# A change to a kernel

A Trainium2 kernel in raw Bass for eight cores. Each change is traced through the code before it is run; then its result is given, and at the end why.

## The inputs

From the reference program:

~~~python
kernel_name = 'mk_seq_preln_d1_jaxref_2048_6dfbfe'
def setup_inputs(seed: int = 0):
    np.random.seed(seed)
    _w = jnp.asarray
    def _L0_attn_setup():
        import jax, jax.numpy as jnp
        import numpy as np
        IN_FEATURES = 2048
        HEAD_NUM = 64
        D = IN_FEATURES // HEAD_NUM
        SCALE = float(np.sqrt(D))
        key = jax.random.key(seed)
        ks = jax.random.split(key, 9)
        F = IN_FEATURES
        x = jax.random.normal(ks[0], (4, 1024, F), dtype=jnp.float32)
        w = lambda k: jax.random.normal(k, (F, F), dtype=jnp.float32) * 0.02
        b = lambda k: jax.random.normal(k, (F,), dtype=jnp.float32) * 0.01
        return {'x': x, 'Wq': w(ks[1]), 'bq': b(ks[2]), 'Wk': w(ks[3]), 'bk': b(ks[4]), 'Wv': w(ks[5]), 'bv': b(ks[6]), 'Wo': w(ks[7]), 'bo': b(ks[8])}
    _L0_attn_in = _L0_attn_setup()
    def _L0_ffn_setup():
        import jax, jax.numpy as jnp
        import numpy as np
        DIM = 2048
        HID = 5632
        ZERO_POINT = 128.0
        def _qlinear(x, wq, scale):
            W = (wq.astype(jnp.float32) - ZERO_POINT) * scale[:, None]
            return jnp.einsum('bsd,hd->bsh', x, W)
        key = jax.random.key(seed)
        ks = jax.random.split(key, 7)
        B, S = (4, 2048)
        sg = jax.random.uniform(ks[1], (HID,)) * (0.02 / np.sqrt(DIM)) + 0.0001
        su = jax.random.uniform(ks[3], (HID,)) * (0.02 / np.sqrt(DIM)) + 0.0001
        sd = jax.random.uniform(ks[5], (DIM,)) * (0.02 / np.sqrt(HID)) + 0.0001
        return {'x': jax.random.normal(ks[0], (B, S, DIM), dtype=jnp.float32), 'wq_gate': jax.random.randint(ks[2], (HID, DIM), 0, 256, dtype=jnp.int32), 's_gate': sg, 'wq_up': jax.random.randint(ks[4], (HID, DIM), 0, 256, dtype=jnp.int32), 's_up': su, 'wq_down': jax.random.randint(ks[6], (DIM, HID), 0, 256, dtype=jnp.int32), 's_down': sd}
    _L0_ffn_in = _L0_ffn_setup()
    _d = {
        "L0_attn_x": _L0_attn_in["x"],
        "L0_attn_Wq": _L0_attn_in["Wq"],
        "L0_attn_bq": _L0_attn_in["bq"],
        "L0_attn_Wk": _L0_attn_in["Wk"],
        "L0_attn_bk": _L0_attn_in["bk"],
        "L0_attn_Wv": _L0_attn_in["Wv"],
        "L0_attn_bv": _L0_attn_in["bv"],
        "L0_attn_Wo": _L0_attn_in["Wo"],
        "L0_attn_bo": _L0_attn_in["bo"],
        "L0_ffn_wq_gate": _L0_ffn_in["wq_gate"],
        "L0_ffn_s_gate": _L0_ffn_in["s_gate"],
        "L0_ffn_wq_up": _L0_ffn_in["wq_up"],
        "L0_ffn_s_up": _L0_ffn_in["s_up"],
        "L0_ffn_wq_down": _L0_ffn_in["wq_down"],
        "L0_ffn_s_down": _L0_ffn_in["s_down"],
    }
    _x0 = _d["L0_attn_x"]
    _d["L0_attn_x"] = jax.random.normal(jax.random.fold_in(jax.random.key(seed), 1), (2, 4096, 2048), dtype=_x0.dtype)
    del _x0
    return _d
~~~

## The kernel

This version passes the check below. Parts that the changes do not touch are left out, as marked.

~~~python
import math
from contextlib import ExitStack
import numpy as np
import concourse.bass as bass
import concourse.mybir as mybir
from concourse.bass_utils import run_bass_kernel_spmd
F32 = mybir.dt.float32
BF16 = mybir.dt.bfloat16
I32 = mybir.dt.int32
AF = mybir.ActivationFunctionType
ALU = mybir.AluOpType
AX = mybir.AxisListType
D = 2048
HID = 5632
NP = 16
TB = 4096
TO = 1024
INVS = 1.0 / math.sqrt(32.0)
EPS = 1e-5
NHC = 44
GRP = 8
GROUPS = [list(range(g0, min(g0 + GRP, NHC))) for g0 in range(0, NHC, GRP)]
NB = [3, 3, 2, 2, 3, 3, 3, 2, 2, 3, 3, 3]
B0 = [sum(NB[:j]) for j in range(12)]
PIECE = [16, 16, 8, 8, 16, 16, 16, 8, 8, 16, 8, 8]
VISITS = [(ps // 2, ps % 2, j) for ps in range(2 * NP) for j in range(12)]
NVIS = len(VISITS)
AHEAD = 6
STAGE_A = {n: [] for n in range(33)}
for tg in range(7):
    STAGE_A[4 * tg + 4].append(("k", 0, tg))
    STAGE_A[4 * tg + 5].append(("v", 0, tg))
    if tg < 2:
        STAGE_A[4 * tg + 6].append(("q", 0, tg))
    elif tg < 5:
        STAGE_A[4 * tg + 6].append(("k", 1, tg - 2))
STAGE_A[19].append(("n", 0, 2))
STAGE_A[27].append(("n", 0, 0))
STAGE_A[32] = [("k", 0, 7), ("v", 0, 7), ("k", 1, 3), ("n", 0, 1), ("k", 1, 4), ("k", 1, 5)]
RING = [it for n in range(33) for it in STAGE_A[n]]
NA = len(RING)
RING += [it for p in range(1, NP)
         for it in [("k", p, g) for g in range(8)] + [("q", p, g) for g in range(2)] + [("v", p, g) for g in range(8)]
         if not (p == 1 and it[0] == "k" and it[2] < AHEAD)]
IDX = {it: r for r, it in enumerate(RING)}
NR = len(RING)
MADE = [sum(1 for it in RING[:r + 1] if it[0] != "n") for r in range(NR)]
V_NUM = {it: i for i, it in enumerate([it for it in RING if it[0] == "v"])}
PIECES = []
_r, _m = NA, 0
for _v in range(NVIS):
    if _r < NR:
        PIECES.append((_r, _m, _m + PIECE[_v % 12]))
        _m += PIECE[_v % 12]
        if _m == 16:
            _r, _m = _r + 1, 0
    else:
        PIECES.append(None)
assert _r == NR
def ends(v):
    return PIECES[v][0] if v >= 0 and PIECES[v] and PIECES[v][2] == 16 else None
UNIT_AT = {(0, 2): 0, (0, 7): 1, (1, 2): 2}
def unit_in(v):
    p, h, j = VISITS[v]
    return UNIT_AT.get((h, j)) if p < NP - 1 else None
UNITS = [sum(1 for v in range(V) if unit_in(v) is not None) for V in range(NVIS + 1)]
OUTS = {}
_o, _m = 0, 0
for _v in range(NVIS - 24, NVIS):
    if _o < 16:
        _m1 = min(15, _m + PIECE[_v % 12])
        OUTS[_v] = (_o, _m, _m1)
        _o, _m = (_o + 1, 0) if _m1 == 15 else (_o, _m1)
assert _o == 16
def scored(p, block):
    j = max(i for i in range(12) if B0[i] <= block)
    return (2 * p + 1) * 12 + j + 1
def build():
    nc = bass.Bass("TRN2", target_bir_lowering=False, dynamic_dma_scratch_size=2048)
    xb = nc.dram_tensor("xb", [TB, D], F32, kind="ExternalInput")
    wq = nc.dram_tensor("wq", [16, 128, D], F32, kind="ExternalInput")
    wk = nc.dram_tensor("wk", [16, 128, D], F32, kind="ExternalInput")
    wv = nc.dram_tensor("wv", [16, 128, D], F32, kind="ExternalInput")
    wo = nc.dram_tensor("wo", [2, 128, 8, D], F32, kind="ExternalInput")
    bq = nc.dram_tensor("bq", [128, 16], F32, kind="ExternalInput")
    bk = nc.dram_tensor("bk", [128, 16], F32, kind="ExternalInput")
    bv = nc.dram_tensor("bv", [128, 16], F32, kind="ExternalInput")
    bo = nc.dram_tensor("bo", [D], F32, kind="ExternalInput")
    wg = nc.dram_tensor("wg", [NHC, 128, D], I32, kind="ExternalInput")
    wu = nc.dram_tensor("wu", [NHC, 128, D], I32, kind="ExternalInput")
    wd = nc.dram_tensor("wd", [NHC, 128, D], I32, kind="ExternalInput")
    sg = nc.dram_tensor("sg", [128, NHC], F32, kind="ExternalInput")
    su = nc.dram_tensor("su", [128, NHC], F32, kind="ExternalInput")
    sd = nc.dram_tensor("sd", [D], F32, kind="ExternalInput")
    out = nc.dram_tensor("out", [TO, D], F32, kind="ExternalOutput")
    featsD = nc.dram_tensor("featsD", [16, 128, TO], BF16)
    woD = nc.dram_tensor("woD", [2, 128, 8, D], BF16)
    normD = nc.dram_tensor("normD", [NP, 128, 2], F32)
    off = [2176]
    def alloc(name, shape, dtype, at=None):
        a = off[0] if at is None else at
        t = nc.alloc_sbuf_tensor_at(name, shape, dtype, offset=a)
        if at is None:
            per = mybir.dt.size(dtype)
            for s in shape[1:]:
                per *= s
            off[0] = a + ((per + 31) // 32) * 32
        return t
# ... lines 109 to 129 left out
    L = 4736
    lnxT = alloc("lnxT", [128, 32 * D], BF16, at=L)
    S = L + 131072
# ... lines 133 to 138 left out
    wqb = alloc("wqb", [128, D], BF16, at=S + 45056)
    vt = [alloc("vt%d" % i, [128, 512], BF16, at=a) for i, a in enumerate((S + 49152, S + 50176))]
    sq = alloc("sq", [128, D], BF16, at=S + 51200)
    T = S + 55296
    ptA = [alloc("ptA0", [128, 1536], BF16, at=T), alloc("ptA1", [128, 1536], BF16, at=T + 3072)]
    ptB = [alloc("ptB0", [128, 1536], BF16, at=T + 6144), alloc("ptB1", [128, 1536], BF16, at=T + 9216)]
    acc = alloc("acc", [128, 6 * 512], F32, at=T + 12288)
    tot = alloc("tot", [128, 1024], F32, at=T + 24576)
# ... lines 147 to 153 left out
    xn = [alloc("xn0", [128, D], BF16, at=S + 28672), alloc("xn1", [128, D], BF16, at=T + 33792)]
    res = alloc("res", [128, 8 * D], F32, at=L)
    featsT = alloc("featsT", [128, 16 * TO], BF16, at=L + 65536)
    wob = [alloc("wob0", [128, 16 * TO], BF16, at=L + 98304), alloc("wob1", [128, 16 * TO], BF16, at=S)]
    wol = alloc("wol", [128, TO], BF16, at=S + 90112)
    bob = alloc("bob", [128, D], F32, at=S + 40960)
    ln2st = [alloc("ln2st0", [128, D], BF16, at=S + 73728), alloc("ln2st1", [128, D], BF16, at=S + 77824)]
    ln2xT = alloc("ln2xT", [128, 16 * TO], BF16, at=L + 98304)
    gub = alloc("gub", [128, GRP * TO], BF16, at=L + 65536)
    wdbA = alloc("wdbA", [128, 4 * D], BF16, at=L + 81920)
    wdbB = alloc("wdbB", [128, 4 * D], BF16, at=S)
    wgi = [alloc("wgi0", [128, D], I32, at=S + 32768), alloc("wgi1", [128, D], I32, at=S + 16384)]
    wui = [alloc("wui0", [128, D], I32, at=S + 65536), alloc("wui1", [128, D], I32, at=S + 24576)]
    wdi = alloc("wdi", [128, D], I32, at=S + 81920)
    wgb = alloc("wgb", [128, D], BF16, at=S + 49152)
    wub = alloc("wub", [128, D], BF16, at=S + 53248)
    sdb = alloc("sdb", [128, D], F32, at=S + 57344)
    gsil = alloc("gsil", [128, TO], BF16, at=S + 90112)
    assert S + 92160 <= 229344
    PSA = nc.alloc_psum_tensor("PSA", [128, 4096], F32)
    def bkf(b, n=1):
        return PSA[:, b * 512:(b + n) * 512]
    def bkb(b):
        return PSA[:, b * 512:(b + 1) * 512].bitcast(BF16)
    lnx = lnxT.ap().rearrange("p (t f) -> p t f", f=D)
    acc3 = acc.ap().rearrange("p (a s q) -> p a s q", s=3, q=512)
    tot2 = tot.ap().rearrange("p (a q) -> p a q", q=512)
    nb4 = nbc.ap().rearrange("p (i a r c) -> p c a i r", a=2, r=16, c=2)
    ln2v = ln2xT.ap().rearrange("p (f t) -> p f t", t=TO)
    ctx = ExitStack()
    def sem(name):
        return ctx.enter_context(nc.semaphore(name))
    g_set, d_set, v_set = sem("g_set"), sem("d_set"), sem("v_set")
    d_x = [sem("d_x%d" % i) for i in range(4)]
    v_st, s_sc, g_nx, t_tr, s_tr = sem("v_st"), sem("s_sc"), sem("g_nx"), sem("t_tr"), sem("s_tr")
    d_wk, d_wk1, d_wq, d_wv = sem("d_wk"), sem("d_wk1"), sem("d_wq"), sem("d_wv")
    t_pr, v_pr, s_pr, d_v = sem("t_pr"), sem("v_pr"), sem("s_pr"), [sem("d_v%d" % i) for i in range(3)]
    g_sq, t_n, v_n, v_km, d_nm, v_kq, s_bd, v_bd = (sem("g_sq"), sem("t_n"), sem("v_n"), sem("v_km"),
                                                    sem("d_nm"), sem("v_kq"), sem("s_bd"), sem("v_bd"))
    t_sa, t_sb, s_xa, s_xb, t_av = sem("t_sa"), sem("t_sb"), sem("s_xa"), sem("s_xb"), sem("t_av")
    v_sm, v_tot, t_dn, s_avs, s_ln, s_rd = (sem("v_sm"), sem("v_tot"), sem("t_dn"), sem("s_avs"),
                                            sem("s_ln"), sem("s_rd"))
    v_ft, d_ft = sem("v_ft"), [sem("d_ft0"), sem("d_ft1")]
    d_wc, d_res, d_fl, d_wo, d_bo, g_bo = (sem("d_wc"), [sem("d_res%d" % i) for i in range(8)],
                                           [sem("d_fl%d" % i) for i in range(3)],
                                           [sem("d_wo%d" % i) for i in range(3)], sem("d_bo"), sem("g_bo"))
    t_op, v_op, t_or, v_or, t_om, v_oe = (sem("t_op"), sem("v_op"), sem("t_or"), sem("v_or"), sem("t_om"),
                                          sem("v_oe"))
    d_sd, v_l2, s_l2, s_lx2, t_l2, s_l2c = (sem("d_sd"), sem("v_l2"), sem("s_l2"), sem("s_lx2"),
                                            sem("t_l2"), sem("s_l2c"))
    d_ff = [sem("d_ff0"), sem("d_ff1")]
    s_dg, s_du, v_dd, t_g, t_u, s_si, v_gu = (sem("s_dg"), sem("s_du"), sem("v_dd"), sem("t_g"),
                                              sem("t_u"), sem("s_si"), sem("v_gu"))
    t_dw, v_de, d_out = sem("t_dw"), sem("v_de"), sem("d_out")
    def weights(kind, p):
        return {"k": wk1 if p == 1 else wkb, "q": wqb, "v": wvb}[kind]
    def loaded(kind, p):
        if kind == "k":
            return (d_wk1, 16) if p == 1 else (d_wk, 16 * max(p, 1))
        return (d_wq if kind == "q" else d_wv), 16 * (p + 1)
    def copied(it):
        r = IDX[it]
        return (v_pr, r + 1) if r < NA else (s_pr, r + 1 - NA)
    def pool(g):
        for tile, val in ((identb[:, :], 0.0), (ones64[:, :], 1.0), (ones32[:, :], 0.0), (epst[:, :], EPS),
                          (n128[:, :], -128.0), (nmax[:, :], 0.0)):
            g.memset(tile, val).then_inc(g_set, 1)
        g.wait_ge(g_set, 6)
        g.affine_select(out=identb[:, :], in_=identb[:, :], compare_op=ALU.not_equal, fill=1.0, base=0,
                        pattern=[[-1, 128]], channel_multiplier=1).then_inc(g_set, 1)
        g.wait_ge(g_set, 7)
        g.memset(ones32[0:64, 0:16], 1.0).then_inc(g_set, 1)
        g.wait_ge(g_set, 8)
        g.memset(ones32[64:128, 16:32], 1.0).then_inc(g_set, 1)
        g.dma_start(out=wkb[:, :], in_=wk[0][:, :]).then_inc(d_wk, 16)
        g.dma_start(out=wvb[:, :], in_=wv[0][:, :]).then_inc(d_wv, 16)
        g.dma_start(out=wqb[:, :], in_=wq[0][:, :]).then_inc(d_wq, 16)
        g.dma_start(out=wk1[:, :], in_=wk[1][:, :]).then_inc(d_wk1, 16)
        def square(p, unit, i):
            if i == 0 and (p or unit != 2):
                g.wait_ge(t_n, 3 * p + unit if p else {0: 1, 1: 2}[unit])
            g.wait_ge(*copied(("q", p, i) if unit == 2 else ("k", p, 4 * unit + i)))
            src = qc[p % 2] if unit == 2 else kc[p % 2]
            c0 = i * 512 if unit == 2 else (4 * unit + i) * 512
            g.tensor_tensor(out=sq[:, i * 512:(i + 1) * 512], in0=src[:, c0:c0 + 512],
                            in1=src[:, c0:c0 + 512], op=ALU.mult).then_inc(g_sq, 1)
        for n in range(32):
            g.wait_ge(s_sc, 3 * n + 3)
            if n >= 2:
                g.wait_ge(t_tr, 2 * (n - 1))
            g.tensor_scalar(out=xn[n % 2][:, :], in0=xst[n % 4][:, :], scalar1=rstd[n % 2][:, :],
                            scalar2=shft[n % 2][:, :], op0=ALU.mult, op1=ALU.add).then_inc(g_nx, 1)
            if n == 15:
                square(0, 2, 0)
                square(0, 2, 1)
            if n == 19:
                g.wait_ge(t_pr, MADE[IDX[("q", 0, 1)]])
                g.dma_start(out=wqb[:, :], in_=wq[1][:, :]).then_inc(d_wq, 16)
            if n == 21:
                for i in range(4):
                    square(0, 0, i)
        for i in range(4):
            square(0, 1, i)
        g.wait_ge(t_pr, MADE[IDX[("v", 0, 7)]])
        g.dma_start(out=wvb[:, :], in_=wv[1][:, :]).then_inc(d_wv, 16)
        for V, (p, h, j) in enumerate(VISITS):
            ps = V // 12
            if h == 0 and p < NP - 1:
                if j in (0, 1):
                    square(p + 1, 0, 2 * j)
                    square(p + 1, 0, 2 * j + 1)
                elif j in (4, 5):
                    square(p + 1, 1, 2 * (j - 4))
                    square(p + 1, 1, 2 * (j - 4) + 1)
                elif j == 9:
                    square(p + 1, 2, 0)
                    square(p + 1, 2, 1)
                if j == 3 and p < NP - 2:
                    g.wait_ge(t_pr, MADE[IDX[("k", p + 1, 7)]])
                    g.dma_start(out=wkb[:, :], in_=wk[p + 2][:, :]).then_inc(d_wk, 16)
            if h == 1 and p < NP - 2:
                if j == 0:
                    g.wait_ge(t_pr, MADE[IDX[("q", p + 1, 1)]])
                    g.dma_start(out=wqb[:, :], in_=wq[p + 2][:, :]).then_inc(d_wq, 16)
                if j == 6:
                    g.wait_ge(t_pr, MADE[IDX[("v", p + 1, 7)]])
                    g.dma_start(out=wvb[:, :], in_=wv[p + 2][:, :]).then_inc(d_wv, 16)
            if h == 1 and j == 5:
                g.dma_start(out=woD[p // 8][:, p % 8, :], in_=wo[p // 8][:, p % 8, :]).then_inc(d_wc, 16)
            if p == NP - 2 and h == 1 and j == 5:
                g.wait_ge(t_pr, MADE[-1])
                g.dma_start(out=bob[:, :], in_=bo.ap().unsqueeze(0).partition_broadcast(128)).then_inc(d_bo, 16)
        g.wait_ge(d_bo, 16)
        for i in range(8):
            g.wait_ge(d_res[i], 16)
            g.tensor_tensor(out=res[:, i * D:(i + 1) * D], in0=res[:, i * D:(i + 1) * D], in1=bob[:, :],
                            op=ALU.add).then_inc(g_bo, 1)
        g.wait_ge(v_ft, 32)
        g.dma_start(out=sdb[:, :], in_=sd.ap().unsqueeze(0).partition_broadcast(128)).then_inc(d_sd, 16)
    def sync(e):
        e.dma_start(out=bqr[:, :], in_=bq[:, :]).then_inc(d_set, 16)
        e.dma_start(out=bks[:, :], in_=bk[:, :]).then_inc(d_set, 16)
        e.dma_start(out=bvs[:, :], in_=bv[:, :]).then_inc(d_set, 16)
        e.dma_start(out=sgc[:, :], in_=sg[:, :]).then_inc(d_set, 16)
        e.dma_start(out=suc[:, :], in_=su[:, :]).then_inc(d_set, 16)
        def values(it):
            _, p, tg = it
            n = V_NUM[it]
            e.wait_ge(*copied(it))
            if p >= 2 and tg == 0:
                e.wait_ge(t_av, 24 * (p - 1))
            if p == 1 and tg == 0:
                e.wait_ge(t_pr, MADE[IDX[("k", 1, 7)]])
            e.dma_start_transpose(out=vc[p % 2][:, tg * 512:(tg + 1) * 512].rearrange("p (c f) -> p c f", f=128),
                                  in_=vt[n % 3][:, :]).then_inc(d_v[n % 3], 16)
        def bound(p):
            e.wait_ge(v_km, p + 1)
            if p:
                e.wait_ge(v_n, 3 * p)
            e.dma_start(out=normD[p][:, :], in_=nmax[:, 2:4]).then_inc(d_nm, 16)
            e.wait_ge(d_nm, 32 * p + 16)
            e.dma_start(out=nbc[:, :], in_=normD[p].rearrange("r c -> (r c)").unsqueeze(0).partition_broadcast(128)
                        ).then_inc(d_nm, 16)
        for n in range(33):
            if n < 32:
                if n >= 4:
                    e.wait_ge(g_nx, n - 3)
                e.dma_start(out=xst[n % 4][:, :], in_=xb[n * 128:(n + 1) * 128, :]).then_inc(d_x[n % 4], 16)
            for it in STAGE_A[max(n - 6, 0)] if n < 32 else sum((STAGE_A[m] for m in range(26, 33)), []):
                if it[0] == "v":
                    values(it)
        bound(0)
        for V, (p, h, j) in enumerate(VISITS):
            r = ends(V - 1)
            if r is not None and RING[r][0] == "v":
                values(RING[r])
            if h == 1 and j == 4 and p < NP - 1:
                bound(p + 1)
            ps = V // 12
            if j == 6 and ps:
                q = ps - 1
                e.wait_ge(v_ft, ps)
                if q // 2 < NP - 1:
                    e.dma_start(out=featsD[q // 2][:, (q % 2) * 512:(q % 2 + 1) * 512],
                                in_=ft[q % 2][:, :]).then_inc(d_ft[q % 2], 16)
            if p == NP - 2 and h == 1 and j == 5:
                e.wait_ge(t_pr, MADE[-1])
                e.wait_ge(d_wc, 16 * 16)
                e.dma_start(out=wob[0][:, :], in_=woD[0].rearrange("r c x -> r (c x)")).then_inc(d_wo[0], 16)
            if p == NP - 2 and h == 1 and j == 7:
                e.wait_ge(d_ft[0], 16 * 15)
                for q in range(NP - 1):
                    e.dma_start(out=featsT[:, q * TO:q * TO + 512], in_=featsD[q][:, 0:512]).then_inc(d_fl[0], 16)
                for i in range(4):
                    e.dma_start(out=res[:, i * D:(i + 1) * D], in_=xb[i * 128:(i + 1) * 128, :]).then_inc(d_res[i], 16)
            if p == NP - 1 and h == 0:
                if j == 0:
# ... lines 351 to 354 left out
                if j == 7:
# ... lines 356 to 358 left out
                    for i in range(4, 8):
                        e.dma_start(out=res[:, i * D:(i + 1) * D], in_=xb[i * 128:(i + 1) * 128, :]).then_inc(d_res[i], 16)
                    e.dma_start(out=wol[:, :], in_=woD[0][:, 7, 1024:2048]).then_inc(d_wo[1], 16)
                    for c in (0, 8):
                        e.dma_start(out=wob[1][:, c * TO:(c + 4) * TO], in_=woD[1][:, c // 2:c // 2 + 2, :].rearrange(
                            "r c x -> r (c x)")).then_inc(d_wo[1], 16)
        e.wait_ge(t_av, NVIS)
        for c in (4, 12):
            e.dma_start(out=wob[1][:, c * TO:(c + 4) * TO], in_=woD[1][:, c // 2:c // 2 + 2, :].rearrange(
                "r c x -> r (c x)")).then_inc(d_wo[2], 16)
        e.wait_ge(v_ft, 32)
        e.wait_ge(g_bo, 8)
        for hc in range(NHC):
            if hc == 1:
# ... lines 373 to 382 left out
        for i in range(8):
            e.wait_ge(v_de, 16 * (len(GROUPS) - 1) + 2 * i + 2)
            e.dma_start(out=out[i * 128:(i + 1) * 128, :], in_=res[:, i * D:(i + 1) * D]).then_inc(d_out, 16)
        e.wait_ge(d_out, 16 * 8)
    def tensor(t):
        def group(r, m0, m1, bank):
            kind, p, tg = RING[r]
            w = weights(kind, p)
            for m in range(m0, m1):
                i = t.matmul(bkf(bank), w[:, m * 128:(m + 1) * 128],
                             lnx[:, 4 * tg:4 * tg + 4, m * 128:(m + 1) * 128], start=(m == 0), stop=(m == 15))
            if m1 == 16:
                i.then_inc(t_pr, 1)
        def unit(p, u, bank, done):
            n = 2 if u == 2 else 4
            for i in range(n):
                k = t.matmul(PSA[32 * i:32 * i + 32, bank * 512:(bank + 1) * 512], ones32[:, :],
                             sq[:, i * 512:(i + 1) * 512], start=True, stop=True)
            k.then_inc(done, 1)
# ... lines 402 to 404 left out
        for n in range(33):
# ... lines 406 to 415 left out
            for it in STAGE_A[n]:
                if r >= 4:
                    t.wait_ge(v_pr, r - 3)
                if it[0] == "n":
                    t.wait_ge(g_sq, squares[it[2]])
                    unit(0, it[2], 4 + r % 4, t_n)
                else:
                    kind, p, tg = it
                    t.wait_ge(*loaded(kind, p))
# ... lines 425 to 428 left out
        def weighted(V):
            p, h, j = VISITS[V]
            if j == 0 and V:
                t.wait_ge(s_avs, V // 12)
            if h == 0:
                for back in (2, 1, 0):
                    n = V_NUM[("v", p, (B0[j] + NB[j] - 1) // 4)] - back
                    if n >= 0:
                        t.wait_ge(d_v[n % 3], 16 * (n // 3 + 1))
            for s in range(NB[j]):
                b = B0[j] + s
                t.matmul(PSA[0:64, 3072:3584], vc[p % 2][:, b * 128:b * 128 + 64],
                         ptA[V % 2][:, s * 512:(s + 1) * 512], start=(b == 0), stop=(b == 31))
                k = t.matmul(PSA[64:128, 3072:3584], vc[p % 2][:, b * 128 + 64:(b + 1) * 128],
                             ptB[V % 2][:, s * 512:(s + 1) * 512], start=(b == 0), stop=(b == 31))
            k.then_inc(t_av, 1)
        def denominators(ps):
            t.wait_ge(v_tot, 2 * ps + 2)
            if ps:
                t.wait_ge(s_ln, ps)
            t.matmul(PSA[0:64, 1024:1536], ones64[:, :], tot[:, 0:512], start=True, stop=True)
            t.matmul(PSA[64:128, 1024:1536], ones64[:, :], tot[:, 512:1024], start=True, stop=True).then_inc(t_dn, 1)
        def out_part(o, m0, m1):
            tt, cb = o // 2, o % 2
            if m0 == 0:
                if o:
                    t.wait_ge(v_op, o)
                else:
                    t.wait_ge(*copied(RING[-1]))
                    t.wait_ge(d_wo[0], 16)
# ... lines 459 to 466 left out
            if m1 == NP - 1:
                k.then_inc(t_op, 1)
        for V, (p, h, j) in enumerate(VISITS):
            if V:
                t.wait_ge(s_xb, V)
            if j == 4 and V > 12:
                t.wait_ge(s_ln, V // 12)
            if j in (4, 9) and UNITS[V]:
                t.wait_ge(v_n, UNITS[V])
            if h == 0 and j == 0 and p:
                t.wait_ge(*copied(("q", p, 1)))
            for s in range(NB[j]):
                b = B0[j] + s
                ka = t.matmul(bkf(s), kc[p % 2][0:64, b * 128:(b + 1) * 128],
                              qc[p % 2][0:64, h * 512:(h + 1) * 512], start=True, stop=True)
                kb = t.matmul(bkf(3 + s), kc[p % 2][64:128, b * 128:(b + 1) * 128],
                              qc[p % 2][64:128, h * 512:(h + 1) * 512], start=True, stop=True)
                if s == NB[j] - 1:
                    ka.then_inc(t_sa, 1)
                    kb.then_inc(t_sb, 1)
# ... lines 487 to 500 left out
            if V in OUTS:
                out_part(*OUTS[V])
        t.wait_ge(s_xb, NVIS)
        weighted(NVIS - 1)
        denominators(2 * NP - 1)
        def turn(tt):
            t.wait_ge(s_lx2, tt + 1)
            for b in range(2):
                if tt:
                    t.wait_ge(s_l2c, 2 * tt - 1 + b)
                for i in range(8):
                    fi = 8 * b + i
                    k = t.transpose(bkb(6 + b)[:, i * 128:(i + 1) * 128],
                                    ln2st[tt % 2][:, fi * 128:(fi + 1) * 128], identb[:, :])
                k.then_inc(t_l2, 1)
        def last_pair(tt):
            if tt:
                t.wait_ge(v_or, tt)
            fi = NP - 1
            for nh in range(2):
                k = t.matmul(bkf(4 + nh), featsT[:, fi * TO + tt * 128:fi * TO + (tt + 1) * 128],
                             wol[:, nh * 512:(nh + 1) * 512], start=True, stop=True)
            k.then_inc(t_or, 1)
        def second_half(tt, quarters):
            for fi in quarters:
                for nh in range(2):
                    k = t.matmul(bkf(2 * (tt % 2) + nh), featsT[:, fi * TO + tt * 128:fi * TO + (tt + 1) * 128],
                                 wob[1][:, fi * TO + nh * 512:fi * TO + (nh + 1) * 512],
                                 start=(fi == 0), stop=(fi == 15))
            return k
# ... lines 531 to 549 left out
        for nh in range(2):
            if nh:
                turn(6)
                turn(7)
                t.wait_ge(s_l2c, 16)
            for w, s_w, dst, t_w in ((wgb, s_dg, 0, t_g), (wub, s_du, 2, t_u)):
                t.wait_ge(s_w, 1)
                if dst:
                    t.wait_ge(v_oe, 8)
                for fi in range(16):
                    k = t.matmul(bkf(dst + nh), w[:, fi * 128:(fi + 1) * 128],
                                 ln2xT[:, fi * TO + nh * 512:fi * TO + (nh + 1) * 512],
                                 start=(fi == 0), stop=(fi == 15))
                if nh:
                    k.then_inc(t_w, 1)
        for gi, grp in enumerate(GROUPS):
            for hc in grp:
                if hc == 0:
# ... lines 568 to 586 left out
            for it in range(16):
# ... lines 588 to 591 left out
                for jj in range(len(grp)):
                    wdbuf, wslot = (wdbA if jj < 4 else wdbB), (jj % 4) * D
                    for nh in range(2):
                        k = t.matmul(bkf(pb + nh), gub[:, jj * TO + qt * 128:jj * TO + (qt + 1) * 128],
# ... lines 596 to 598 left out
    def scalar(s):
        s.wait_ge(g_set, 9)
        def scale_and_shift(n, stats, done):
            i = n % 2
            s.wait_ge(stats, 6 * n + 6)
            s.activation(out=lnv[i][:, :], in_=mv[i][:, 1:2], func=AF.Ln, bias=epst[:, :],
                         scale=1.0).then_inc(done, 1)
            s.wait_ge(done, 3 * n + 1)
            s.activation(out=rstd[i][:, :], in_=lnv[i][:, :], func=AF.Exp, bias=0.0,
                         scale=-0.5).then_inc(done, 1)
            s.wait_ge(done, 3 * n + 2)
            s.activation(out=shft[i][:, :], in_=negm[i][:, :], func=AF.Identity, bias=0.0,
                         scale=rstd[i][:, :]).then_inc(done, 1)
        def turned(n):
            for b in range(2):
                s.wait_ge(t_tr, 2 * n + b + 1)
                s.copy(out=lnxT[:, n * D + b * 1024:n * D + (b + 1) * 1024],
                       in_=bkb(2 * (n % 2) + b)).then_inc(s_tr, 1)
# ... lines 617 to 623 left out
        def out_of(r):
            kind, p, tg = RING[r]
            s.wait_ge(t_pr, MADE[r])
            if kind == "k":
                if p >= 2:
                    s.wait_ge(t_sb, scored(p - 2, 4 * tg + 3))
                dst, bias, scale = kc[p % 2][:, tg * 512:(tg + 1) * 512], bks, 1.0
            elif kind == "q":
                if p >= 2:
                    s.wait_ge(t_sb, 24 * (p - 1))
                dst, bias, scale = qc[p % 2][:, tg * 512:(tg + 1) * 512], bqs, INVS
            else:
                n = V_NUM[RING[r]]
                s.wait_ge(d_v[n % 3], 16 * (n // 3))
                dst, bias, scale = vt[n % 3][:, :], bvs, 1.0
            s.activation(out=dst, in_=bkf(7), func=AF.Identity, bias=bias[:, p:p + 1],
                         scale=scale).then_inc(s_pr, 1)
        def bound(p):
            s.wait_ge(v_kq, 3 * p + 3)
            s.activation(out=kq[:, 6:8], in_=kq[:, 4:6], func=AF.Ln, bias=0.0, scale=1.0).then_inc(s_bd, 1)
            s.wait_ge(s_bd, 2 * p + 1)
            s.activation(out=kq[:, 6:8], in_=kq[:, 6:8], func=AF.Exp, bias=0.0, scale=0.5).then_inc(s_bd, 1)
        def reciprocals(ps):
            s.wait_ge(t_dn, ps + 1)
            if ps:
                s.wait_ge(v_ft, ps)
            s.activation(out=rden[:, :], in_=bkf(2), func=AF.Ln, bias=0.0, scale=1.0).then_inc(s_ln, 1)
            s.wait_ge(s_ln, ps + 1)
            s.activation(out=rden[:, :], in_=rden[:, :], func=AF.Exp, bias=0.0, scale=-1.0).then_inc(s_rd, 1)
        def features(ps):
            s.wait_ge(t_av, 12 * ps + 12)
            if ps:
                s.wait_ge(v_ft, ps)
            s.copy(out=avs[:, :], in_=bkf(6)).then_inc(s_avs, 1)
        bound(0)
        for V, (p, h, j) in enumerate(VISITS):
            if h == 0 and j == 0:
                s.wait_ge(v_bd, p + 1)
            r = ends(V - 1)
            if r is not None:
                out_of(r)
            if V >= 2:
                s.wait_ge(t_av, V - 1)
                s.wait_ge(v_sm, 2 * (V - 1))
            w = NB[j] * 512
            for half, (t_s, s_x, pt, bank) in enumerate(((t_sa, s_xa, ptA, 0), (t_sb, s_xb, ptB, 3))):
                s.wait_ge(t_s, V + 1)
                s.activation(out=pt[V % 2][:, 0:w], in_=PSA[:, bank * 512:bank * 512 + w], func=AF.Exp,
                             bias=biasP[p % 2][:, half:half + 1], scale=1.0).then_inc(s_x, 1)
            if j == 0 and V:
                features(V // 12 - 1)
            if j == 2 and V > 12:
                reciprocals(V // 12 - 1)
            if h == 1 and j == 8 and p < NP - 1:
                bound(p + 1)
        features(2 * NP - 1)
        reciprocals(2 * NP - 1)
        def gate_weights(hc):
            s.wait_ge(d_ff[hc % 2], 48 * (hc // 2 + 1))
            if hc:
                s.wait_ge(t_g, hc)
            s.activation(out=wgb[:, :], in_=wgi[hc % 2][:, :], func=AF.Identity, bias=n128[:, :],
                         scale=1.0).then_inc(s_dg, 1)
        def up_weights(hc):
            if hc:
                s.wait_ge(t_u, hc)
            s.activation(out=wub[:, :], in_=wui[hc % 2][:, :], func=AF.Identity, bias=n128[:, :],
                         scale=1.0).then_inc(s_du, 1)
        gate_weights(0)
        up_weights(0)
        def turned_again(tt):
            for b in range(2):
                s.wait_ge(t_l2, 2 * tt + b + 1)
                s.copy(out=ln2v[:, 8 * b:8 * b + 8, tt * 128:(tt + 1) * 128],
                       in_=bkb(6 + b).rearrange("p (f t) -> p f t", t=128)).then_inc(s_l2c, 1)
        for tt in range(8):
            if tt >= 2:
                s.wait_ge(s_lx2, tt - 1)
            scale_and_shift(tt, v_l2, s_l2)
            s.wait_ge(s_l2, 3 * tt + 3)
            if tt >= 2:
                s.wait_ge(t_l2, 2 * (tt - 1))
            s.activation(out=ln2st[tt % 2][:, :], in_=res[:, tt * D:(tt + 1) * D], func=AF.Identity,
                         bias=shft[tt % 2][:, :], scale=rstd[tt % 2][:, :]).then_inc(s_lx2, 1)
            if tt:
                turned_again(tt - 1)
        turned_again(7)
        def silu(hc):
            s.wait_ge(t_g, hc + 1)
            if hc:
                s.wait_ge(v_gu, hc)
            s.activation(out=gsil[:, :], in_=bkf(0, 2), func=AF.Silu, bias=0.0,
                         scale=sgc[:, hc:hc + 1]).then_inc(s_si, 1)
# ... lines 717 to 721 left out
    def vector(v):
        v.wait_ge(d_set, 80)
        v.tensor_scalar(out=bqs[:, :], in0=bqr[:, :], scalar1=INVS, scalar2=0.0, op0=ALU.mult,
                        op1=ALU.add).then_inc(v_set, 1)
        v.wait_ge(v_set, 1)
        def statistics(n, src, done, ones):
            i = n % 2
            if n >= 2:
                v.wait_ge(ones, 3 * (n - 1))
            for c in range(4):
                v.bn_stats(out=stat[i][:, 6 * c:6 * c + 6], in_=src[:, 512 * c:512 * (c + 1)]).then_inc(done, 1)
            v.wait_ge(done, 6 * n + 4)
            v.bn_aggr(out=mv[i][:, :], in_=stat[i][:, :]).then_inc(done, 1)
            v.wait_ge(done, 6 * n + 5)
            v.tensor_scalar(out=negm[i][:, :], in0=mv[i][:, 0:1], scalar1=-1.0, scalar2=0.0, op0=ALU.mult,
                            op1=ALU.add).then_inc(done, 1)
        def out_of(r, bank):
            kind, p, tg = RING[r]
            v.wait_ge(t_pr, MADE[r])
            if kind == "k":
                v.tensor_scalar(out=kc[p % 2][:, tg * 512:(tg + 1) * 512], in0=bkf(bank), scalar1=1.0,
                                scalar2=bks[:, p:p + 1], op0=ALU.mult, op1=ALU.add).then_inc(v_pr, 1)
            elif kind == "q":
                v.tensor_scalar(out=qc[p % 2][:, tg * 512:(tg + 1) * 512], in0=bkf(bank), scalar1=INVS,
                                scalar2=bqs[:, p:p + 1], op0=ALU.mult, op1=ALU.add).then_inc(v_pr, 1)
            else:
                n = V_NUM[RING[r]]
                if n >= 3:
                    v.wait_ge(d_v[n % 3], 16 * (n // 3))
                v.tensor_scalar(out=vt[n % 3][:, :], in0=bkf(bank), scalar1=1.0, scalar2=bvs[:, p:p + 1],
                                op0=ALU.mult, op1=ALU.add).then_inc(v_pr, 1)
        def maxima(p, u, bank, count, done):
            rows = slice(0, 64) if u == 2 else slice(0, 128)
            v.wait_ge(t_n, count)
            if p and u == 0:
                v.wait_ge(d_nm, 32 * p)
            v.reduce_max(out=nmax[rows, {0: 0, 1: 1, 2: 2}[u]:{0: 1, 1: 2, 2: 3}[u]],
                         in_=PSA[rows, bank * 512:(bank + 1) * 512], axis=AX.X).then_inc(done, 1)
        def key_maximum(p, own, count):
            v.wait_ge(own, count)
            v.tensor_max(nmax[:, 3:4], nmax[:, 0:1], nmax[:, 1:2]).then_inc(v_km, 1)
        def product(p):
            v.wait_ge(d_nm, 32 * p + 32)
            if p:
                v.wait_ge(s_bd, 2 * p)
            v.reduce_max(out=kq[:, 0:2], in_=nb4[:, 0, :, 0:2, 0], axis=AX.X).then_inc(v_kq, 1)
            v.reduce_max(out=kq[:, 2:4], in_=nb4[:, 1, :, 0:4, 0], axis=AX.X).then_inc(v_kq, 1)
            v.wait_ge(v_kq, 3 * p + 2)
            v.tensor_mul(kq[:, 4:6], kq[:, 0:2], kq[:, 2:4]).then_inc(v_kq, 1)
        def negative(p):
            v.wait_ge(s_bd, 2 * p + 2)
            v.tensor_scalar(out=biasP[p % 2][:, :], in0=kq[:, 6:8], scalar1=1.0, scalar2=-1.0, op0=ALU.add,
                            op1=ALU.mult).then_inc(v_bd, 1)
        r = 0
        for n in range(33):
            if n < 32:
                v.wait_ge(d_x[n % 4], 16 * (n // 4 + 1))
                statistics(n, xst[n % 4], v_st, s_sc)
            for it in STAGE_A[max(n - 3, 0)] if n < 32 else sum((STAGE_A[m] for m in range(29, 33)), []):
                if it[0] == "n":
                    maxima(0, it[2], 4 + r % 4, {2: 1, 0: 2, 1: 3}[it[2]], v_pr)
                    if it[2] == 1:
                        key_maximum(0, v_pr, r + 1)
                else:
                    out_of(r, 4 + r % 4)
                r += 1
        product(0)
        negative(0)
        def total(ps):
            if ps:
                v.wait_ge(t_dn, ps)
            v.wait_ge(v_sm, 24 * ps + 24)
            v.tensor_tensor(out=tot2, in0=acc3[:, :, 0, :], in1=acc3[:, :, 1, :], op=ALU.add).then_inc(v_tot, 1)
            v.wait_ge(v_tot, 2 * ps + 1)
            v.tensor_tensor(out=tot2, in0=tot2, in1=acc3[:, :, 2, :], op=ALU.add).then_inc(v_tot, 1)
        def feature(ps):
            p, h = ps // 2, ps % 2
            v.wait_ge(s_avs, ps + 1)
            v.wait_ge(s_rd, ps + 1)
            if p < NP - 1:
                dst = ft[h][:, :]
                if p:
                    v.wait_ge(d_ft[h], 16 * p)
            else:
                dst = featsT[:, p * TO + h * 512:p * TO + (h + 1) * 512]
                v.wait_ge(t_pr, MADE[-1])
            v.tensor_tensor(out=dst, in0=avs[:, :], in1=rden[:, :], op=ALU.mult).then_inc(v_ft, 1)
        def out_part(o):
            tile = res[:, (o // 2) * D + (o % 2) * 512:(o // 2) * D + (o % 2 + 1) * 512]
            v.wait_ge(t_op, o + 1)
            v.wait_ge(g_bo, o // 2 + 1)
            v.scalar_tensor_tensor(out=tile, in0=bkf(7), scalar=0.0, in1=tile, op0=ALU.add,
                                   op1=ALU.add).then_inc(v_op, 1)
        for V, (p, h, j) in enumerate(VISITS):
            if V - 1 in OUTS and OUTS[V - 1][2] == NP - 1:
                out_part(OUTS[V - 1][0])
            u = unit_in(V - 1) if V else None
            if u is not None:
                maxima(p + 1, u, 5, 3 * (p + 1) + u + 1, v_n)
                if u == 1:
                    key_maximum(p + 1, v_n, UNITS[V])
            if j == 0 and V:
                total(V // 12 - 1)
            if h == 1 and j == 7 and p < NP - 1:
                product(p + 1)
            if h == 1 and j == 9 and p < NP - 1:
                negative(p + 1)
            if j == 4 and V > 12:
                feature(V // 12 - 1)
            w = NB[j] * 512
            for half, (s_x, pt) in enumerate(((s_xa, ptA), (s_xb, ptB))):
                v.wait_ge(s_x, V + 1)
                dst = acc[:, half * 1536:half * 1536 + w]
                src = pt[V % 2][:, 0:w]
                if j == 0:
                    if V and half == 0:
                        v.wait_ge(v_tot, V // 6)
                    v.tensor_copy(out=dst, in_=src).then_inc(v_sm, 1)
                else:
                    v.wait_ge(v_sm, 2 * V + half - 1)
                    v.tensor_tensor(out=dst, in0=dst, in1=src, op=ALU.add).then_inc(v_sm, 1)
        total(2 * NP - 1)
        feature(2 * NP - 1)
        for tt in range(8):
            for t_o, n, bank, done in ((t_or, tt, 4, v_or), (t_om, tt, 2 * (tt % 2), v_oe)):
                hf = 0 if done is v_or else 1
                tile = res[:, tt * D + hf * 1024:tt * D + (hf + 1) * 1024]
                v.wait_ge(t_o, n + 1)
                v.scalar_tensor_tensor(out=tile, in0=bkf(bank, 2), scalar=0.0, in1=tile,
                                       op0=ALU.add, op1=ALU.add).then_inc(done, 1)
            v.wait_ge(v_or, tt + 1)
            v.wait_ge(v_oe, tt + 1)
            statistics(tt, res[:, tt * D:(tt + 1) * D], v_l2, s_l2)
        v.wait_ge(d_sd, 16)
        for gi, grp in enumerate(GROUPS):
            for jj, hc in enumerate(grp):
                v.wait_ge(d_ff[hc % 2], 48 * (hc // 2 + 1))
                if gi:
                    v.wait_ge(t_dw, 16 * gi)
                else:
                    v.wait_ge(t_om, 8)
                v.scalar_tensor_tensor(out=(wdbA if jj < 4 else wdbB)[:, (jj % 4) * D:(jj % 4 + 1) * D],
                                       in0=wdi[:, :], scalar=-128.0, in1=sdb[:, :], op0=ALU.add,
                                       op1=ALU.mult).then_inc(v_dd, 1)
                v.wait_ge(t_u, hc + 1)
                v.wait_ge(s_si, hc + 1)
                v.scalar_tensor_tensor(out=gub[:, jj * TO:(jj + 1) * TO], in0=bkf(2, 2),
                                       scalar=suc[:, hc:hc + 1], in1=gsil[:, :], op0=ALU.mult,
                                       op1=ALU.mult).then_inc(v_gu, 1)
            for it in range(16):
                qt, fh, pb = it // 2, it % 2, 4 + 2 * (it % 2)
                tile = res[:, qt * D + fh * 1024:qt * D + (fh + 1) * 1024]
                v.wait_ge(t_dw, gi * 16 + it + 1)
                if gi:
                    v.wait_ge(v_de, 16 * gi)
                v.scalar_tensor_tensor(out=tile, in0=bkf(pb, 2), scalar=0.0, in1=tile,
                                       op0=ALU.add, op1=ALU.add).then_inc(v_de, 1)
    with nc.Block() as blk:
        blk.gpsimd(pool)
# ... lines 881 to 886 left out
def prep_inputs(L0_attn_x, L0_attn_Wq, L0_attn_bq, L0_attn_Wk, L0_attn_bk,
# ... lines 888 to 892 left out
    def by_row(w, n, dt):
        return c(np.asarray(w, dt).reshape(16, 128, n, 128).transpose(2, 1, 0, 3).reshape(n, 128, D))
    def columns(b, n):
        return c(np.asarray(b, np.float32).reshape(n, 128).T)
    shared = {
        "wq": by_row(L0_attn_Wq, 16, np.float32), "wk": by_row(L0_attn_Wk, 16, np.float32),
        "wv": by_row(L0_attn_Wv, 16, np.float32),
        "wo": c(np.asarray(L0_attn_Wo, np.float32).reshape(16, 128, 2, 1024).transpose(2, 1, 0, 3)
                .reshape(2, 128, 8, D)),
        "bq": columns(L0_attn_bq, 16), "bk": columns(L0_attn_bk, 16), "bv": columns(L0_attn_bv, 16),
# ... lines 903 to 916 left out
def kernel(**inputs):
    in_maps = prep_inputs(**inputs)
    nc = build()
    res = run_bass_kernel_spmd(nc, in_maps, core_ids=list(range(8)))
    outs = [np.asarray(res.results[i]["out"], dtype=np.float32) for i in range(8)]
    return np.concatenate(outs, axis=0).reshape(2, TB, D)
~~~

## The check

Each version is built for the chip and then run in the instruction-level simulator with its race detector on. The run must end, and the outputs must be finite and agree with the reference within bounds. A version can fail by a data race, a semaphore race, a deadlock, NaN or inf, wrong values, a read of memory that it has not written, or a refusal by the build. The simulator fills memory that was never written with NaN and refuses most reads of bytes that still belong to an earlier tile.

## Change 1, to the kernel above

~~~diff
--- before.py
+++ after.py
@@ -64,6 +64,7 @@
     p, h, j = VISITS[v]
     return UNIT_AT.get((h, j)) if p < NP - 1 else None
 UNITS = [sum(1 for v in range(V) if unit_in(v) is not None) for V in range(NVIS + 1)]
+P_ADDS = [2 * sum(1 for _, _, j in VISITS[:v] if NB[j] == 3) for v in range(NVIS + 1)]
 OUTS = {}
 _o, _m = 0, 0
 for _v in range(NVIS - 24, NVIS):
@@ -191,6 +192,7 @@
     g_sq, t_n, v_n, v_km, d_nm, v_kq, s_bd, v_bd = (sem("g_sq"), sem("t_n"), sem("v_n"), sem("v_km"),
                                                     sem("d_nm"), sem("v_kq"), sem("s_bd"), sem("v_bd"))
     t_sa, t_sb, s_xa, s_xb, t_av = sem("t_sa"), sem("t_sb"), sem("s_xa"), sem("s_xb"), sem("t_av")
+    g_sm = sem("g_sm")
     v_sm, v_tot, t_dn, s_avs, s_ln, s_rd = (sem("v_sm"), sem("v_tot"), sem("t_dn"), sem("s_avs"),
                                             sem("s_ln"), sem("s_rd"))
     v_ft, d_ft = sem("v_ft"), [sem("d_ft0"), sem("d_ft1")]
@@ -283,11 +285,23 @@
             if p == NP - 2 and h == 1 and j == 5:
                 g.wait_ge(t_pr, MADE[-1])
                 g.dma_start(out=bob[:, :], in_=bo.ap().unsqueeze(0).partition_broadcast(128)).then_inc(d_bo, 16)
-        g.wait_ge(d_bo, 16)
-        for i in range(8):
-            g.wait_ge(d_res[i], 16)
-            g.tensor_tensor(out=res[:, i * D:(i + 1) * D], in0=res[:, i * D:(i + 1) * D], in1=bob[:, :],
-                            op=ALU.add).then_inc(g_bo, 1)
+            if NB[j] == 3:
+                for half, (s_x, pt) in enumerate(((s_xa, ptA), (s_xb, ptB))):
+                    g.wait_ge(s_x, V + 1)
+                    src, dst = pt[V % 2][:, 1024:1536], acc3[:, half, 2, :]
+                    if j == 0:
+                        if V:
+                            g.wait_ge(v_tot, V // 6)
+                        g.tensor_copy(out=dst, in_=src).then_inc(g_sm, 1)
+                    else:
+                        g.wait_ge(g_sm, P_ADDS[V] + half - 1)
+                        g.tensor_tensor(out=dst, in0=dst, in1=src, op=ALU.add).then_inc(g_sm, 1)
+            if p == NP - 1 and (12 * h + j) % 2 and 12 * h + j < 16:
+                i = (12 * h + j) // 2
+                g.wait_ge(d_bo, 16)
+                g.wait_ge(d_res[i], 16)
+                g.tensor_tensor(out=res[:, i * D:(i + 1) * D], in0=res[:, i * D:(i + 1) * D], in1=bob[:, :],
+                                op=ALU.add).then_inc(g_bo, 1)
         g.wait_ge(v_ft, 32)
         g.dma_start(out=sdb[:, :], in_=sd.ap().unsqueeze(0).partition_broadcast(128)).then_inc(d_sd, 16)
     def sync(e):
@@ -665,6 +679,7 @@
             if V >= 2:
                 s.wait_ge(t_av, V - 1)
                 s.wait_ge(v_sm, 2 * (V - 1))
+                s.wait_ge(g_sm, P_ADDS[V - 1])
             w = NB[j] * 512
             for half, (t_s, s_x, pt, bank) in enumerate(((t_sa, s_xa, ptA, 0), (t_sb, s_xb, ptB, 3))):
                 s.wait_ge(t_s, V + 1)
@@ -793,6 +808,7 @@
             v.wait_ge(v_sm, 24 * ps + 24)
             v.tensor_tensor(out=tot2, in0=acc3[:, :, 0, :], in1=acc3[:, :, 1, :], op=ALU.add).then_inc(v_tot, 1)
             v.wait_ge(v_tot, 2 * ps + 1)
+            v.wait_ge(g_sm, P_ADDS[12 * ps + 12])
             v.tensor_tensor(out=tot2, in0=tot2, in1=acc3[:, :, 2, :], op=ALU.add).then_inc(v_tot, 1)
         def feature(ps):
             p, h = ps // 2, ps % 2
@@ -828,7 +844,7 @@
                 negative(p + 1)
             if j == 4 and V > 12:
                 feature(V // 12 - 1)
-            w = NB[j] * 512
+            w = 1024
             for half, (s_x, pt) in enumerate(((s_xa, ptA), (s_xb, ptB))):
                 v.wait_ge(s_x, V + 1)
                 dst = acc[:, half * 1536:half * 1536 + w]
~~~

### Trace

**Step 1. Hunks in order.**
- `P_ADDS` is a Python list of 385 entries: two per earlier visit with `NB[j] == 3`.
- `g_sm` is a new semaphore.
- Pool's visit loop gains an accumulation of the third slice, `pt[V % 2][:, 1024:1536]` into `acc3[:, half, 2, :]`.
- The residual-bias block, which ran after the visit loop, moves inside it at p = 15, at odd `12 * h + j` below 16. It touches `res`, `bob`, `d_bo`, `d_res`, `g_bo`.
- Scalar adds `s.wait_ge(g_sm, P_ADDS[V - 1])`.
- Vector's `total` adds `v.wait_ge(g_sm, P_ADDS[12 * ps + 12])`.
- Vector's accumulation width becomes 1024.

**Step 2. Counts of `P_ADDS`.** NB is 3 at j = 0, 1, 4, 5, 6, 9, 10, 11, so eight visits and 16 adds per pass. P_ADDS[12] = 16, P_ADDS[384] = 512. The largest index used is 12*31+12 = 384, inside the list. Vector's `total(31)` waits for 512, and Pool makes 32*16 = 512 increments.

**Step 3. Is each slice of acc covered?** acc3 is [128, 2, 3, 512], half stride 1536. Vector writes columns 0..1023 of each half, Pool 1024..1535. At j = 2, 3, 7, 8 the width was already 1024. Pool writes slice 2 first at j = 0 with `tensor_copy`, before any add. All operands are SBUF BF16 or F32, so the Trainium skill's PSUM page, which bars GpSimd from PSUM, raises no objection. Legal and complete.

**Step 4. Pool read-after-write on acc.** For half 0 at V = 1: P_ADDS[1] + 0 - 1 = 1, the copy of half 0 at V = 0. For half 1: 2, the copy of half 1. At V = 4, P_ADDS[4] = 4: half 0 waits 3 and half 1 waits 4, the two adds of V = 1. The skill's GPSIMD page says consecutive Pool instructions are no barrier between cores, but here each wait is on the producer's own completion count, and each partition stays with its core. Closed by `g.wait_ge(g_sm, P_ADDS[V] + half - 1)`.

**Step 5. Can scalar overwrite pt while Pool reads it?** Scalar at V writes `pt[V % 2]`, last read for V-2. P_ADDS[V - 1] covers visits 0..V-2. At V = 2 it is P_ADDS[1] = 2, both Pool reads of V = 0. Closed. Pool's overwrite of acc slice 2 at the next pass waits `v_tot` for V//6 = 2*ps, which counts the second add of `total(ps-1)`. Closed.

**Step 6. Later overlays.** sdb at S+57344..S+65536 overlies ptA and ptB. Pool issues its load after `g.wait_ge(v_ft, 32)`, and feature 31 follows `total(31)`, which waited for g_sm 512. wui0 starts at S+65536 and touches ptB1 and acc; sync waits for v_ft 32 before the weight loop. No unordered access there.

**Step 7. New coupling: can Pool stall scalar in a middle pair?** Scalar V now needs Pool through V-2, and Pool V needs s_xb V+1. Pair p finishes groups as k6, k7 at j = 0, 1; q1 at j = 4; v7 at h = 1, j = 3; then k0..k5 of p+2. Pool's squares at j = 0, 1 need k0..k3 of p+1, made in the previous pair (for p = 0, in stage A). At j = 4, 5 they need k4..k7, copied by scalar visit 2. At j = 9 they need q1, copied at visit 5. The t_pr waits at h = 1, j = 0 and 6 concern q1 and v7, already produced. The unit sums at visits 2, 7 and (1, 2) need squares from Pool visits 1, 5 and 9; the unit lines themselves are left out. The middle pairs advance.

**Step 8. The bias adds against vector's `out_part`.** By OUTS, o = 0 ends at relative visit 1's predecessor, so vector at relative visit 1 waits for g_bo 1, which Pool gives at relative visit 1 after s_xb. That needs only vector visits before it. o = 2 at visit 4 needs g_bo 2, from visit 3; o = 14 at visit 19 needs g_bo 8, from visit 15. The pacing is consistent, provided `d_bo` and each `d_res[i]` arrive.

**Step 9. Do `d_res[i]` arrive?** Pool at p = 15, h = 0, j = 1 executes `g.wait_ge(d_bo, 16)` then `g.wait_ge(d_res[0], 16)`. d_bo comes from Pool's own transfer at (14, 1, 5), already issued. d_res[0] comes from sync at (14, 1, 7). Sync must first pass (14, 1, 5):

`e.wait_ge(t_pr, MADE[-1])` and `e.wait_ge(d_wc, 16 * 16)`.

t_pr reaches its last value at tensor visit (14, 1, 3). The value 256 of d_wc needs sixteen transfers. The increments are in Pool's loop: `if h == 1 and j == 5: g.dma_start(out=woD[p // 8]...).then_inc(d_wc, 16)`. There is one per p, for p = 0..15. By (14, 1, 5) Pool has issued fifteen, value 240. The sixteenth belongs to (15, 1, 5), relative visit 17 of p = 15.

**Step 10. Did that wait ever pass before the change?** Yes. In the old loop at p = 15 Pool had no wait: the square and reload branches require p < NP-1 or p < NP-2. After the bob load at (14, 1, 5) it ran straight to (15, 1, 5) and issued the sixteenth copy at once; the d_res waits came only after the loop. That explains why a wait for 16*16 at p = 14 worked.

**Step 11. Following it now.** Pool at (15, 0, 1) stops on `g.wait_ge(d_res[0], 16)`, sixteen visits short of the copy. Sync stops at `e.wait_ge(d_wc, 16 * 16)` with 240 and never issues the d_res[0] load, which is later in its queue. Each waits for the other. DMA timing cannot help: the sixteenth transfer has not been issued. Pool's printed function is whole and holds the visible d_wc increments; sixteen of them make exactly the 256. Omitted sync lines 351 to 354 come after the blocked wait and cannot help.

**Step 12. Would something stop even earlier?** With sync blocked at (14, 1, 5), its step (14, 1, 6), which stores ft[0], and `bound` at (14, 1, 4) need a look. `bound(15)` sits at j = 4, before the block, so product and negative for p = 15 proceed. The missing ft[0] store matters to no feature write before p = 15, whose features go to featsT. Tensor's `out_part(0)` waits for d_wo[0], which sync issues only after the d_wc wait, so tensor also stops at (15, 0, 0) after its scores. Scalar may still finish early exponentials, yet nothing carries Pool past d_res[0].

**Step 13. Weighing.** The accumulation split itself is ordered on every access. The moved bias adds, together with Pool's new pacing by s_xa and s_xb, put the sixteenth woD copy behind events that depend on it. The cycle is Pool → d_res[0] → sync → d_wc 256 → Pool, and holds on every schedule. No race or wrong value was found ahead of it. The forecast is a hang in the last pair.

Verdict before the run: it deadlocks (chance of passing: 3 in 100).

### Result

The version deadlocked.

~~~text
DeadlockException: Deadlock detected!
simulate(): machine quiescent with 5 timeline(s) still parked — deadlock:
  Core 0: PE waits for SP, SP waits for PL, PL waits for ACT, ACT waits for PE.
  Core 0: PE is stuck at I-14062 (EventSemaphore, just before kernel.py:478): d_wo0 (Sem157) is 0 and must be >= 16. SP I-2746 (DMACopy, kernel.py:356) would add 16, but comes 1 instruction after I-2745, where SP is stuck.
  Core 0: SP is stuck at I-2745 (EventSemaphore, just before kernel.py:356): d_wc (Sem145) is 240 and must be >= 256. PL I-2238 (DMACopy, kernel.py:284) would add 16, but comes 84 instructions after I-2154, where PL is stuck.
  Core 0: PL is stuck at I-2154 (EventSemaphore, just before kernel.py:298): s_xa (Sem132) is 361 and must be >= 362. ACT I-23581 (Activation, kernel.py:686) would add 1, but comes 1 instruction after I-23580, where ACT is stuck; 22 more instructions would add to it.
  Core 0: ACT is stuck at I-23580 (EventSemaphore, just before kernel.py:686): t_sa (Sem130) is 361 and must be >= 362. PE I-14084 (Matmult, kernel.py:494) would add 1, but comes 22 instructions after I-14062, where PE is stuck; 22 more instructions would add to it.
  Core 0: DVE is stuck at I-27289 (EventSemaphore, just before kernel.py:829): t_op (Sem162) is 0 and must be >= 1. PE I-14078 (Matmult, kernel.py:478) would add 1, but comes 16 instructions after I-14062, where PE is stuck; 15 more instructions would add to it.
~~~

## Trying a fix

Steps 9 to 11 found it: SP has d_wc 240 of 256, because PL's sixteenth copy, I-2238, waits at (15, 1, 5). Via step 12's d_wo0, PE and ACT hold PL at s_xa 362, before d_res[0]. The repair must issue that copy by (14, 1, 5).

~~~diff
--- before.py
+++ after.py
@@ -281,6 +281,7 @@
                     g.wait_ge(t_pr, MADE[IDX[("v", p + 1, 7)]])
                     g.dma_start(out=wvb[:, :], in_=wv[p + 2][:, :]).then_inc(d_wv, 16)
-            if h == 1 and j == 5:
-                g.dma_start(out=woD[p // 8][:, p % 8, :], in_=wo[p // 8][:, p % 8, :]).then_inc(d_wc, 16)
+            if h == 1 and j == 5 and p < NP - 1:
+                for c in ((p, p + 1) if p == NP - 2 else (p,)):
+                    g.dma_start(out=woD[c // 8][:, c % 8, :], in_=wo[c // 8][:, c % 8, :]).then_inc(d_wc, 16)
             if p == NP - 2 and h == 1 and j == 5:
                 g.wait_ge(t_pr, MADE[-1])
~~~

Fourteen single copies and a pair at p = 14 make 256 on d_wc before Pool enters the last pair, so sync can load wob[0] and res. The sixteenth copy reads and writes DRAM slices that nothing earlier touches. The remaining risk is Pool's wait for d_res[4] at (15, 0, 9): sync issues that load at (15, 0, 7), behind left-out lines that likely need only earlier visits. The bias counts precede each out_part. Chance of passing: 88 in 100.

The patched version passed the check.

The run confirms that sixteen copies issued by (14, 1, 5) break the cycle; no run was made on a chip. The patch cures the fault, adds no wait and keeps the split and the moved adds. The try's "must issue that copy by (14, 1, 5)" is too strict: ahead of Pool's `s_x` wait at (15, 0, 1) would do. Its "make 256 on d_wc before Pool enters the last pair" holds for the issue of the copies: Pool does not wait for them to land, and sync's own wait does. Its forecast for (15, 0, 9) guessed at left-out lines; the pass shows only that they allow it.

## Why change 1 failed

The rule is the code's: a wait cannot be met by an increment queued behind a wait that depends on it. `e.wait_ge(d_wc, 16 * 16)` was safe only because Pool ran to V = 377 without a wait in the last pair; the new `g.wait_ge(s_x, V + 1)` ended that. These are ordinary queue and semaphore waits, so a chip would hang too; not run there.

The trace in hindsight. The root was right, the blocking wait wrong. Steps 9 and 10 decided it: `d_wc` stops at 240, and the old loop had no Pool wait at p = 15.

Step 11, "Pool at (15, 0, 1) stops on `g.wait_ge(d_res[0], 16)`", is false: the `s_x` wait stands earlier in that visit, and Pool stops there. Step 12, "nothing carries Pool past d_res[0]", names the same wrong wait: Pool never reaches it. Step 13, "The cycle is Pool → d_res[0] → sync → d_wc 256 → Pool", names a cycle that the moved add does make in the code, but not the one that stopped this run: that one runs through PE and ACT, and needs no moved bias add.

Step 12 did see PE stop at (15, 0, 0). The patched version keeps the split and the moved adds, so the simulator accepts both.

To carry over. When waits are added to a queue that ran ahead freely, list every later increment on that queue and check that no other engine needs one of them before those waits can be met.
